# A change to a kernel

A Trainium2 kernel in raw Bass. Each change is traced through the code before it is run; then its result is given, and at the end why.

## The inputs

From the reference program:

~~~python
kernel_name = 'mk_flamingo_gated_d1_seqx_r4_4e4fe0'
~~~

The reference program's inputs, by name, type and shape:

~~~text
x: float32 [2, 1024, 256]
ctx_768: float32 [2, 64, 192]
g_xattn: float32 [1]
g_ffn: float32 [1]
L0_xattn_g_x: float32 [256]
L0_xattn_b_x: float32 [256]
L0_xattn_g_c: float32 [192]
L0_xattn_b_c: float32 [192]
L0_xattn_Wq: float32 [256, 1024]
L0_xattn_Wk: float32 [192, 1024]
L0_xattn_Wv: float32 [192, 1024]
L0_xattn_Wo: float32 [1024, 256]
L0_ffn_router_w: float32 [256, 8]
L0_ffn_router_b: float32 [8]
L0_ffn_w1: float32 [8, 256, 512]
L0_ffn_b1: float32 [8, 512]
L0_ffn_w2: float32 [8, 512, 256]
L0_ffn_b2: float32 [8, 256]
L0_ffn_sw1: float32 [2, 256, 512]
L0_ffn_sb1: float32 [2, 512]
L0_ffn_sw2: float32 [2, 512, 256]
L0_ffn_sb2: float32 [2, 256]
~~~

## The kernel

This version passes the check below. Parts that the changes do not touch are left out, as marked.

~~~python
import numpy as np
import concourse.bass as bass
from concourse import mybir
from contextlib import ExitStack
F32 = mybir.dt.float32
F32R = mybir.dt.float32r
I32 = mybir.dt.int32
U32 = mybir.dt.uint32
ALU = mybir.AluOpType
ACT = mybir.ActivationFunctionType
AX = mybir.AxisListType
P = 128
BATCH, SEQ, D = 2, 1024, 256
TOK = BATCH * SEQ
NT = TOK // P
TPB = SEQ // P
KD = D // P
H, DH, CTX, CDIM = 16, 64, 64, 192
NPAIR = H // 2
HJ = H * CTX
KC, CK = 2, CDIM // 2
E, S, HID = 8, 2, 512
HC = HID // P
SHC = S * HC
TOPK = 2
SLOT_TILES = TOK * TOPK // P + E - 1
SLOTS = SLOT_TILES * P
SUB = 256
TPS = SUB // P
NSUB = TOK // SUB
EARLY = 6
PAIRS = SHC // 2
BANK = 512
INNER = H * DH
EPS = 1e-5
SCALE = 1.0 / np.sqrt(DH)
BIAS_ROWS = E + S
GROUPS = ((0, 4), (4, NT))
LEAD = 4
ROW = D + 1
GROUP_OUT = 4
COPIES = 3
GAP = 32
def build(nc, x, ctx, g_xattn, g_ffn, g_x, b_x, g_c, b_c, Wq, Wk, Wv, Wo,
          router_w, router_b, w1, b1, w2, b2, sw1, sb1, sw2, sb2, out):
    st = ExitStack()
    with st:
        def sb(name, shape, dt=F32):
            return st.enter_context(nc.sbuf_tensor(name, shape, dt))
        def sem(name):
            return st.enter_context(nc.semaphore(name))
        psum = st.enter_context(nc.psum_tensor("psum", [P, 8 * BANK], F32))
        bank = [psum[:, i * BANK:(i + 1) * BANK] for i in range(8)]
        x_slot = nc.dram_tensor("x_slot", [SLOTS, ROW], F32, kind="Internal").ap()
        y_tok = nc.dram_tensor("y_tok", [TOPK * TOK + SLOTS, D], F32, kind="Internal").ap()
        HT_WORDS, W_WORDS, SW_WORDS = SHC * SUB, E * HC * D, S * KD * HID
        AT_X = 0
        AT_COLS = AT_X + NT * D
        AT_Y = AT_COLS + 2 * KD * SUB
        AT_YT = AT_Y + NT * ROW
        AT_W = AT_YT + KD * TOK
        AT_SW = AT_W + 2 * W_WORDS
        AT_STEP = AT_SW + 4 * SW_WORDS
        AT_W2 = AT_STEP + 2 * SUB * 2 + 2 * HT_WORDS
        END = AT_W2 + W_WORDS
        assert AT_COLS + W_WORDS <= AT_YT + EARLY * KD * SUB
        ALIGN = 32
        origin = -(-nc.sbuf_base // ALIGN) * ALIGN
        sb("mapped", [P, END])
        def at_words(name, shape, word, dt=F32):
            return nc.alloc_sbuf_tensor_at(name, shape, dt, offset=origin + 4 * word)
        def split(name, shape, hi_word, lo_word):
            return (at_words(name + "_hi", shape, hi_word, F32R), at_words(name + "_lo", shape, lo_word, F32R))
        xs_all = at_words("xs_all", [P, NT, D], AT_X)
        y_all = at_words("y_all", [P, NT, ROW], AT_Y)
        yT = at_words("yT", [P, NT, KD, P], AT_YT)
        A_WORDS = BATCH * KD * HJ
        A = split("A", [P, BATCH, KD, HJ], AT_W, AT_W + A_WORDS)
        VW = split("VW", [P, BATCH, NPAIR, D], AT_W + 2 * A_WORDS, AT_W + 3 * A_WORDS)
# ... lines 80 to 91 left out
        def row_of(word, specs):
            got = []
            for name, shape, dt in specs:
                got.append(at_words(name, shape, word, dt))
                word += int(np.prod(shape[1:]))
                word = -(-word // 8) * 8
            return got, word
# ... lines 99 to 101 left out
        (Eb0, Eb1, half_sum, zbuf, xn_raw, xn_hi, xn_lo, ybuf, yTb, pt_hi, pt_lo, vbd), scratch = row_of(AT_STEP, [
            ("Eb0", [P, H, CTX], F32), ("Eb1", [P, H, CTX], F32), ("half_sum", [P, H, CTX // 2], F32),
            ("zbuf", [P, 2, D], F32), ("xn_raw", [P, 2, KD, P], F32), ("xn_hi", [P, 2, KD, P], F32R),
            ("xn_lo", [P, 2, KD, P], F32R), ("ybuf", [P, 2, D], F32), ("yTb", [P, 2, KD, P], F32),
            ("pt_hi", [P, NPAIR, P], F32R), ("pt_lo", [P, NPAIR, P], F32R), ("vbd", [P, NPAIR, BATCH, P], F32)])
        Eb = (Eb0, Eb1)
        NVEC = SHC + 2 * KD + 2 * KC + E * HC
        PADT, PADE = NT // 2, E // 2
# ... lines 110 to 127 left out
        def shared_buffers(name, cols_at, stage_at):
            return (split(name + "_cols", [P, TPS, KD, P], cols_at, cols_at + KD * SUB),
                    at_words(name + "_stage", [P, 2, 2, SUB], stage_at),
                    split(name + "_hT", [P, SHC, SUB], stage_at + 4 * SUB, stage_at + 4 * SUB + HT_WORDS))
# ... lines 132 to 140 left out
        ident = sb("ident", [P, P])
# ... lines 142 to 147 left out
        rw_sb = sb("rw_sb", [P, KD, E])
        rb_bc = sb("rb_bc", [P, E])
# ... lines 150 to 155 left out
        mv1 = sb("mv1", [P, NT, 2])
        ve1 = sb("ve1", [P, NT])
        ra, rq, rb, r1 = (sb(n, [P, NT]) for n in ("ra", "rq", "rb", "r1"))
# ... lines 159 to 161 left out
        lg = sb("lg", [P, 2, E])
        v8, i8 = sb("v8", [P, 2, 8]), sb("i8", [P, 2, 8], U32)
        val = sb("val", [P, NT, TOPK])
        idx = sb("idx", [P, NT, TOPK])
# ... lines 166 to 176 left out
        NX = 4
# ... lines 178 to 188 left out
        st1_ready, mv1_ready, r1_step, r1_ready, tg_ready, htg_ready = (
            sem(n) for n in ("st1_ready", "mv1_ready", "r1_step", "r1_ready", "tg_ready", "htg_ready"))
        z_ready, zt_psum, xn_raw_ready, xn_hi_ready, xn_ready, s_psum, max_ready, sub_ready, exp_ready = (
            sem(n) for n in ("z_ready", "zt_psum", "xn_raw_ready", "xn_hi_ready", "xn_ready", "s_psum", "max_ready",
                             "sub_ready", "exp_ready"))
        half_ready, sum_ready, rcp_ready, p_ready, pt_psum, pt_hi_ready, pt_lo_ready, o_psum = (
            sem(n) for n in ("half_ready", "sum_ready", "rcp_ready", "p_ready", "pt_psum", "pt_hi_ready", "pt_lo_ready",
                             "o_psum"))
        x1_ready, st2_ready, mv2_ready, ve2_ready, r2_ready, y_ready, y_kept = (
            sem(n) for n in ("x1_ready", "st2_ready", "mv2_ready", "ve2_ready", "r2_ready", "y_ready", "y_kept"))
        yt_psum, yt_ready, l_psum, l_ready, val_ready, idx_ready, top_kept = (
            sem(n) for n in ("yt_psum", "yt_ready", "l_psum", "l_ready", "val_ready", "idx_ready", "top_kept"))
# ... lines 201 to 219 left out
        y_tok_tiles = y_tok[0:TOPK * TOK, :].rearrange("(k t p) d -> p k t d", k=TOPK, p=P)
        block = st.enter_context(nc.Block())
        def at(t):
            return bass.ds(t, 1)
        def peeled(t):
            return isinstance(t, int)
        STEPS = range(-LEAD, NT + 2)
        LOOP0, LOOP1 = LEAD, NT - LEAD
        VW_BANKS = (1, 6, 7)
        def attention(eng, step, before_first=None):
            for i in range(STEPS.start, LOOP0):
                if i == 0 and before_first:
                    before_first()
                step(i, i % 2, lambda t: 0 <= t < NT, i)
            with eng.Fori(0, (LOOP1 - LOOP0) // 2) as j:
                for par in range(2):
                    step(LOOP0 + par + j * 2, par, lambda t: True, None)
            for i in range(LOOP1, STEPS.stop):
                step(i, i % 2, lambda t: 0 <= t < NT, i)
        SW_PIECE = 2 * SW_WORDS // 8
        SW_STEPS = {LOOP1: (0,), LOOP1 + 1: (1,), LOOP1 + 2: (2,), LOOP1 + 3: (3,), LOOP1 + 4: (4, 5), LOOP1 + 5: (6, 7)}
        SPLIT_W1 = 2
        W1_PER = E // (EARLY - SPLIT_W1)
        def shared_early(eng, step):
            for c in range(1, SPLIT_W1):
                step(c, early, split_w1=False, more=True)
            with eng.Fori(SPLIT_W1, EARLY - 1) as c:
                step(c, early, split_w1=True, more=True)
            step(EARLY - 1, early, split_w1=True, more=False)
        ROUTED0 = 5
        ROUTED1 = SLOT_TILES - 2
        def routed(eng, step):
            for s in range(ROUTED0):
                step(s, s % 2)
            with eng.Fori(0, (ROUTED1 - ROUTED0) // 2) as j:
                for u in range(2):
                    step(j * 2 + (u + ROUTED0), (u + ROUTED0) % 2)
            for s in range(ROUTED1, SLOT_TILES):
                step(s, s % 2)
        def tiles_before(s, par):
            return (s // 2) * 16 if peeled(s) else (s - par) * 8
# ... lines 261 to 288 left out
            def load(s, par):
                sp.wait_ge(xt_lo, s - 1)
                sp.dma_start(xsl[:, par, :], x_slot_tiles[at(s)].rearrange("a p d -> p (a d)")
                             ).then_inc(xsl_loaded[par], 16)
# ... lines 293 to 309 left out
        def _(pool):
# ... lines 311 to 342 left out
            def counters_and_zeros():
                nc.gpsimd.iota(iota_e_i[:, :], [[1, E]], base=0, channel_multiplier=0).then_inc(counters, 1)
                nc.gpsimd.iota(iota_tile_i[:, :], [[P, NT]], base=0, channel_multiplier=0).then_inc(counters, 1)
                nc.gpsimd.iota(iota_slot_i[:, :], [[1, SLOT_TILES]], base=0, channel_multiplier=0).then_inc(counters, 1)
                nc.gpsimd.iota(spare[:, :], [[P, SLOT_TILES]], base=TOPK * TOK, channel_multiplier=1).then_inc(counters, 1)
                nc.gpsimd.memset(comb_cur[:, :, :], 0.0).then_inc(counters, 1)
                nc.gpsimd.memset(zero_row[:, 0:D], 0.0).then_inc(zeros_ready, 1)
                nc.gpsimd.iota(zero_row[:, D:].bitcast(I32), [[1, 1]], base=TOPK * TOK + SLOTS, channel_multiplier=0
                               ).then_inc(zeros_ready, 1)
                pool.wait_ge(kv_psum, 4)
                name_rows(0)
            def name_rows(choice):
                return nc.gpsimd.iota(y_all[:, :, D:].bitcast(I32), [[P, NT], [1, 1]], base=choice * TOK,
                                      channel_multiplier=1).then_inc(second_choice, 1)
            def step(i, par, has, fixed):
                q = 1 - par
                if has(i - 1):
                    pool.wait_ge(mv2_ready, i)
                    nc.gpsimd.tensor_tensor(ve2[:, q:q + 1], mv2[:, q, 1:2], eps_col[:, :], ALU.add).then_inc(ve2_ready, 1)
                    pool.wait_ge(ve2_ready, i)
                    nc.gpsimd.tensor_tensor(r2[:, q:q + 1], ve2[:, q:q + 1], minus_half[:, 0:1], ALU.pow
                                            ).then_inc(r2_ready, 1)
                if has(i + 1):
                    pool.wait_ge(exp_ready, i + 2)
                    if fixed is None or i >= 0:
                        pool.wait_ge(sum_ready, i + 1)
                    nc.gpsimd.tensor_tensor(half_sum[:, :, :], Eb[q][:, :, 0:CTX // 2], Eb[q][:, :, CTX // 2:], ALU.add
                                            ).then_inc(half_ready, 1)
                    pool.wait_ge(rcp_ready, i + 2)
                    nc.gpsimd.tensor_tensor(Eb[q][:, :, :], Eb[q][:, :, :],
                                            rinv[:, q, :].unsqueeze(2).broadcast_to([P, H, CTX]), ALU.mult
                                            ).then_inc(p_ready, 1)
                if has(i + 3):
                    pool.wait_ge(xn_hi_ready, i + 4)
                    nc.gpsimd.tensor_tensor(xn_lo[:, q, :, :], xn_raw[:, q, :, :], xn_hi[:, q, :, :].bitcast(F32),
                                            ALU.subtract).then_inc(xn_ready, 1)
                if has(i - 1):
                    pool.wait_ge(y_ready, i)
                    nc.gpsimd.tensor_copy(y_all[:, at(i - 1), 0:D].rearrange("p a d -> p (a d)"), ybuf[:, q, :]
                                          ).then_inc(y_kept, 1)
                if fixed in SW_STEPS:
                    for n in SW_STEPS[fixed]:
                        piece = slice(n * SW_PIECE, (n + 1) * SW_PIECE)
                        pool.wait_ge(sw_hi_ready, n + 1)
                        nc.gpsimd.tensor_tensor(sw_s[1][:, piece], sw_raw[:, piece], sw_s[0][:, piece].bitcast(F32),
                                                ALU.subtract).then_inc(sw_ready, 1)
            attention(pool, step, counters_and_zeros)
            (cols_h, cols_l), stage, (hT_h, hT_l) = early
            def columns_rest(c):
                pool.wait_ge(cols_hi, c + 1)
                nc.gpsimd.tensor_tensor(cols_l[:, :, :, :], yT[:, c * TPS:(c + 1) * TPS, :, :],
                                        cols_h[:, :, :, :].bitcast(F32), ALU.subtract).then_inc(cols_ready, 1)
            columns_rest(0)
            for j in range(PAIRS):
                pool.wait_ge(sh_hi, j + 1)
                pair = slice(2 * j, 2 * j + 2)
                nc.gpsimd.tensor_tensor(hT_l[:, pair, :], stage[:, j % 2, :, :], hT_h[:, pair, :].bitcast(F32),
                                        ALU.subtract).then_inc(sh_lo, 1)
            columns_rest(1)
            pool.wait_ge(pos_ready, 1)
            pool.wait_ge(zero_filled, 16)
            for k in range(TOPK):
                if k:
                    pool.wait_ge(scattered, 16 * NT)
                    name_rows(k)
                pool.wait_ge(second_choice, k + 1)
                for t in range(NT):
                    nc.gpsimd.indirect_dma_start(x_slot, bass.IndirectOffsetOnAxis(ap=pos[:, k, t:t + 1], axis=0),
                                                 y_all[:, t, :], None).then_inc(scattered, 16)
            for e in range(1, E, 2):
                pool.wait_ge(w2_hi_ready, e + 1)
                nc.gpsimd.tensor_tensor(w2_s[1][:, e, :, :], w2_raw[:, e, :, :], w2_s[0][:, e, :, :].bitcast(F32),
                                        ALU.subtract).then_inc(w2_pool, 1)
# ... lines 416 to 420 left out
        def _(act):
# ... lines 422 to 448 left out
            for dst, scale in ((kbd, SCALE), (vbd, 1.0)):
                for g in range(2):
                    act.wait_ge(kv_psum, n + 1)
                    src = bank[1 + n][:, :].rearrange("p (c b j) -> p c b j", c=NPAIR // 2, b=BATCH)
                    for a in range(2):
                        rows = slice(a * DH, (a + 1) * DH)
                        nc.scalar.activation(dst[rows, g * 4:(g + 1) * 4, :, a * CTX:(a + 1) * CTX], src[rows],
                                             ACT.Copy, scale=float(scale)).then_inc(kv_ready, 1)
                    n += 1
            for n in range(8):
# ... lines 459 to 463 left out
            def values_out():
                for n in range(8):
                    act.wait_ge(vw_psum, n + 1)
                    b, c = n // 4, (n % 4) * 2
                    nc.scalar.activation(VW[0][:, b, c:c + 2, :], bank[VW_BANKS[n % 3]].rearrange("p (c n) -> p c n", c=2),
                                         ACT.Copy).then_inc(vw_hi, 1)
            def step(i, par, has, fixed):
                q = 1 - par
                if has(i):
                    if fixed is None or i >= 1:
                        act.wait_ge(o_psum, i)
                    for g in range(2):
                        act.wait_ge(pt_psum, i * 2 + (g + 1))
                        last = nc.scalar.activation(pt_hi[:, g * 4:(g + 1) * 4, :],
                                                    bank[6 + g][:, :].rearrange("p (c n) -> p c n", c=4), ACT.Copy)
                    last.then_inc(pt_hi_ready, 1)
                if has(i - 1):
                    act.wait_ge(yt_psum, i)
                    if fixed is None or i >= 3:
                        act.wait_ge(l_psum, i - 2)
                    src = bank[7][:, 0:D].rearrange("p (k n) -> p k n", k=KD)
                    nc.scalar.activation(yTb[:, q, :, :], src, ACT.Copy)
                    nc.scalar.activation(yT[:, at(i - 1), :, :].rearrange("p a k n -> p (a k) n"), src, ACT.Copy
                                         ).then_inc(yt_ready, 1)
                if has(i + 3):
                    act.wait_ge(zt_psum, i + 4)
                    if fixed is None or i >= -1:
                        act.wait_ge(s_psum, i + 2)
                    for k in range(KD):
                        last = nc.scalar.activation(xn_raw[:, q, k, :], bank[0][:, k * P:(k + 1) * P], ACT.Identity,
                                                    bias=bx_col[:, k:k + 1], scale=gx_col[:, k:k + 1])
                    last.then_inc(xn_raw_ready, 1)
                    act.wait_ge(xn_raw_ready, i + 4)
                    nc.scalar.activation(xn_hi[:, q, :, :], xn_raw[:, q, :, :], ACT.Copy).then_inc(xn_hi_ready, 1)
                if has(i + 2):
                    act.wait_ge(sub_ready, i + 3)
                    nc.scalar.activation(Eb[par][:, :, :], Eb[par][:, :, :], ACT.Exp).then_inc(exp_ready, 1)
                if fixed in SW_STEPS:
                    if fixed == LOOP1:
                        act.wait_ge(ld_sw, 32)
                    for n in SW_STEPS[fixed]:
                        piece = slice(n * SW_PIECE, (n + 1) * SW_PIECE)
                        nc.scalar.activation(sw_s[0][:, piece], sw_raw[:, piece], ACT.Copy).then_inc(sw_hi_ready, 1)
            attention(act, step, values_out)
            def columns(c, buffers):
                nc.scalar.activation(buffers[0][0][:, :, :, :], yT[:, bass.ds(c * TPS, TPS), :, :], ACT.Copy
                                     ).then_inc(cols_hi, 1)
            def shared(c, buffers):
                _, stage, (hT_h, _) = buffers
                for j in range(PAIRS):
                    act.wait_ge(sh_psum, c * PAIRS + (j + 1))
                    if not (peeled(c) and c * PAIRS + j < 2):
                        act.wait_ge(sh_lo, c * PAIRS + (j - 1))
                    for u in range(2):
                        last = nc.scalar.activation(stage[:, j % 2, u, :], bank[2 + j][:, u * SUB:(u + 1) * SUB], ACT.Gelu,
                                                    bias=sb1_col[:, 2 * j + u:2 * j + u + 1])
                    last.then_inc(sh_raw, 1)
                    act.wait_ge(sh_raw, c * PAIRS + (j + 1))
                    nc.scalar.activation(hT_h[:, 2 * j:2 * j + 2, :], stage[:, j % 2, :, :], ACT.Copy).then_inc(sh_hi, 1)
            act.wait_ge(yt_ready, NT)
            columns(0, early)
            act.wait_ge(dif_ready, 1)
            nc.scalar.activation(ex[:, :], dif[:, :], ACT.Exp).then_inc(ex_ready, 1)
            act.wait_ge(y_kept, NT)
            shared(0, early)
            columns(1, early)
            def shared_step(c, buffers, split_w1, more):
                shared(c, buffers)
                if more:
                    columns(c + 1, buffers)
                if split_w1:
                    act.wait_ge(ld_w1, 16)
                    part = bass.ds((c - SPLIT_W1) * W1_PER, W1_PER)
                    nc.scalar.activation(w1_s[0][:, part, :, :], w1_raw[:, part, :, :], ACT.Copy).then_inc(w1_hi_ready, 1)
            shared_early(act, shared_step)
            def w2_round(e):
                nc.scalar.activation(w2_s[0][:, e, :, :], w2_raw[:, e, :, :], ACT.Copy).then_inc(w2_hi_ready, 1)
            def turned(s, par):
                act.wait_ge(xt_psum, s + 1)
                nc.scalar.activation(xsT_hi[:, :, :], bank[par][:, 0:D].rearrange("p (k n) -> p k n", k=KD), ACT.Copy
                                     ).then_inc(xt_hi, 1)
            def output(s, par):
                act.wait_ge(ye_psum, s + 1)
                if not peeled(s) or s >= 2:
                    act.wait_ge(y_stored[par], tiles_before(s, par))
                nc.scalar.activation(ysl[:, par, :], bank[6 + par][:, 0:D], ACT.Copy).then_inc(ye_ready, 1)
# ... lines 550 to 581 left out
        def _(pe):
# ... lines 583 to 620 left out
            def values():
                pe.wait_ge(ld_o, 16)
                for n in range(8):
                    if n >= 3:
                        pe.wait_ge(vw_lo, n - 2)
                    for u in range(2):
                        b, c = n // 4, (n % 4) * 2 + u
                        last = nc.tensor.matmul(bank[VW_BANKS[n % 3]][:, u * D:(u + 1) * D], vbd[:, c, b, :], wo_sb[:, c, :],
                                                start=True, stop=True)
                    last.then_inc(vw_psum, 1)
                pe.wait_ge(vw_lo, 8)
            def step(i, par, has, fixed):
                q = 1 - par
                if has(i):
                    pe.wait_ge(p_ready, i + 1)
                    for c in range(NPAIR):
                        last = nc.tensor.transpose(bank[6 + c // 4][:, (c % 4) * P:(c % 4 + 1) * P],
                                                   Eb[par][:, 2 * c:2 * c + 2, :].rearrange("p h j -> p (h j)"), ident[:, :])
                        if c % 4 == 3:
                            last.then_inc(pt_psum, 1)
                if has(i + 2):
                    pe.wait_ge(xn_ready, i + 3)
                    if fixed is None or i >= 0:
                        pe.wait_ge(sub_ready, i + 1)
                    b = (i + 2) // TPB
                    for g in range(2):
                        n = 0
                        for x_part, a_part in ((xn_hi, A[0]), (xn_hi, A[1]), (xn_lo, A[0])):
                            for k in range(KD):
                                last = nc.tensor.matmul(bank[2 + 2 * par + g][:, :], x_part[:, par, k, :],
                                                        a_part[:, at(b), k, g * BANK:(g + 1) * BANK
                                                               ].rearrange("p b n -> p (b n)"),
                                                        start=(n == 0), stop=(n == 3 * KD - 1))
                                n += 1
                    last.then_inc(s_psum, 1)
                if has(i - 1):
                    pe.wait_ge(y_ready, i)
                    if has(i):
                        pe.wait_ge(pt_lo_ready, i + 1)
                    for k in range(KD):
                        last = nc.tensor.transpose(bank[7][:, k * P:(k + 1) * P], ybuf[:, q, k * P:(k + 1) * P], ident[:, :])
                    last.then_inc(yt_psum, 1)
                if has(i + 3):
                    pe.wait_ge(z_ready, i + 4)
                    if fixed is None or i >= 2:
                        pe.wait_ge(l_ready, i - 1)
                    if fixed is None or i >= -2:
                        pe.wait_ge(xn_raw_ready, i + 3)
                    for k in range(KD):
                        last = nc.tensor.transpose(bank[0][:, k * P:(k + 1) * P], zbuf[:, q, k * P:(k + 1) * P], ident[:, :])
                    last.then_inc(zt_psum, 1)
                if has(i):
                    pe.wait_ge(pt_hi_ready, i + 1)
                    if fixed is None or i >= 1:
                        pe.wait_ge(x1_ready, i)
                    b = i // TPB
                    n = 0
                    for p_part, v_part in ((pt_hi, VW[0]), (pt_hi, VW[1]), (pt_lo, VW[0])):
                        if p_part is pt_lo:
                            pe.wait_ge(pt_lo_ready, i + 1)
                        for c in range(NPAIR):
                            last = nc.tensor.matmul(bank[1][:, 0:D], p_part[:, c, :],
                                                    v_part[:, at(b), c, :].rearrange("p b n -> p (b n)"),
                                                    start=(n == 0), stop=(n == 3 * NPAIR - 1))
                            n += 1
                    last.then_inc(o_psum, 1)
                if has(i - 1):
                    pe.wait_ge(yt_ready, i)
                    if has(i + 3):
                        pe.wait_ge(xn_raw_ready, i + 4)
                    if fixed is not None and i >= 2:
                        pe.wait_ge(l_ready, i - 1)
                    for k in range(KD):
                        last = nc.tensor.matmul(bank[0][:, 0:E], yTb[:, q, k, :], rw_sb[:, k, :],
                                                start=(k == 0), stop=(k == KD - 1))
                    last.then_inc(l_psum, 1)
            attention(pe, step, values)
            def hidden(c, buffers, pairs=range(PAIRS)):
                (cols_h, cols_l), _, _ = buffers
                pe.wait_ge(cols_ready, c + 1)
                for j in pairs:
                    if not peeled(c) or c >= 1:
                        pe.wait_ge(sh_raw, (c - 1) * PAIRS + (j + 1))
                    for u in range(2):
                        s, hc = (2 * j + u) // HC, (2 * j + u) % HC
                        n = 0
                        for w_part, x_part in ((sw1_s[0], cols_h), (sw1_s[1], cols_h), (sw1_s[0], cols_l)):
                            for k in range(KD):
                                last = nc.tensor.matmul(bank[2 + j][:, u * SUB:(u + 1) * SUB],
                                                        w_part[:, s, k, hc * P:(hc + 1) * P], x_part[:, :, k, :],
                                                        start=(n == 0), stop=(n == 3 * KD - 1))
                                n += 1
                    last.then_inc(sh_psum, 1)
            def project(c, buffers):
                _, _, (hT_h, hT_l) = buffers
                outs = [bank[6 + t][:, 0:D] for t in range(TPS)]
                def bias_columns():
                    pe.wait_ge(comb_ready, c + 1)
                    for t in range(TPS):
                        last = nc.tensor.transpose(bank[0][0:COPIES * GAP, t * P:(t + 1) * P], comb_cur[:, t, :], ident[:, :])
                    last.then_inc(ct_psum, 1)
                def products(j, h_part, w_parts, start=False):
                    for t in range(TPS):
                        for m in (2 * j, 2 * j + 1):
                            for w_part in w_parts:
                                nc.tensor.matmul(outs[t], h_part[:, m, t * P:(t + 1) * P], w_part[:, m, :],
                                                 start=start and m == 2 * j and w_part is w_parts[0], stop=False)
# ... lines 728 to 755 left out
            def shared_step(c, buffers, split_w1, more):
                hidden(c, buffers)
                project(c, buffers)
            shared_early(pe, shared_step)
            def turn(s, par):
                pe.wait_ge(xsl_loaded[par], tiles_before(s, par) + 16)
                if not peeled(s) or s >= 2:
                    pe.wait_ge(xt_lo, s - 1)
                for k in range(KD):
                    last = nc.tensor.transpose(bank[par][:, k * P:(k + 1) * P], xsl[:, par, k * P:(k + 1) * P], ident[:, :])
                last.then_inc(xt_psum, 1)
# ... lines 767 to 819 left out
        def _(dve):
# ... lines 821 to 834 left out
            def statistics(first, end):
                for t in range(first, end):
                    if t % (NT // NX) == 0:
                        dve.wait_ge(ld_x[t // (NT // NX)], 16)
                    nc.vector.bn_stats(st1[:, t, :], xs_all[:, t, :]).then_inc(st1_ready, 1)
                for t in range(first, end):
                    dve.wait_ge(st1_ready, t + 1)
                    nc.vector.bn_aggr(mv1[:, t, :], st1[:, t, :]).then_inc(mv1_ready, 1)
# ... lines 843 to 852 left out
            def rest():
                for n in range(8):
# ... lines 855 to 857 left out
                    nc.vector.tensor_tensor(VW[1][:, b, c:c + 2, :],
                                            bank[VW_BANKS[n % 3]].rearrange("p (c n) -> p c n", c=2),
                                            VW[0][:, b, c:c + 2, :].bitcast(F32), ALU.subtract).then_inc(vw_lo, 1)
                dve.wait_ge(ld_b2, (2 + 2 * COPIES) * 16)
                nc.vector.tensor_copy(bias_rows[:, :], b2_rows[:, :]).then_inc(b2_hi, 1)
# ... lines 863 to 866 left out
                dve.wait_ge(tg_ready, 1)
                nc.vector.tensor_scalar(half_tg[:, :], tg[:, 1:2], 1.0 / S, None, ALU.mult).then_inc(htg_ready, 1)
                dve.wait_ge(counters, 5)
                nc.vector.tensor_copy(iota_e[:, :], iota_e_i[:, :]).then_inc(htg_ready, 1)
                nc.vector.tensor_copy(iota_tile[:, :], iota_tile_i[:, :]).then_inc(htg_ready, 1)
                nc.vector.tensor_copy(iota_slot[:, :], iota_slot_i[:, :]).then_inc(htg_ready, 1)
            def alone():
                dve.wait_ge(consts, 2)
            def step(i, par, has, fixed):
                q = 1 - par
                if has(i - 1):
                    dve.wait_ge(o_psum, i)
                    row = xs_all[:, at(i - 1), :].rearrange("p a d -> p (a d)")
                    nc.vector.scalar_tensor_tensor(row, bank[1][:, 0:D], tg[:, 0:1], row, ALU.mult, ALU.add
                                                   ).then_inc(x1_ready, 1)
                    alone()
                    dve.wait_ge(x1_ready, i)
                    nc.vector.bn_stats(st2[:, q, :], row).then_inc(st2_ready, 1)
                    alone()
                    dve.wait_ge(st2_ready, i)
                    nc.vector.bn_aggr(mv2[:, q, :], st2[:, q, :]).then_inc(mv2_ready, 1)
                if has(i - 2):
                    dve.wait_ge(l_psum, i - 1)
                    nc.vector.tensor_tensor(lg[:, par, :], bank[0][:, 0:E], rb_bc[:, :], ALU.add).then_inc(l_ready, 1)
                    alone()
                    dve.wait_ge(l_ready, i - 1)
                    nc.vector.max(v8[:, par, :], lg[:, par, :]).then_inc(val_ready, 1)
                    alone()
                    dve.wait_ge(val_ready, i - 1)
                    nc.vector.max_index(i8[:, par, :], v8[:, par, :], lg[:, par, :]).then_inc(idx_ready, 1)
                    dve.wait_ge(idx_ready, i - 1)
                    nc.vector.tensor_copy(val[:, at(i - 2), :].rearrange("p a k -> p (a k)"), v8[:, par, 0:TOPK]
                                          ).then_inc(top_kept, 1)
                    nc.vector.tensor_copy(idx[:, at(i - 2), :].rearrange("p a k -> p (a k)"), i8[:, par, 0:TOPK]
                                          ).then_inc(top_kept, 1)
                if has(i):
                    dve.wait_ge(pt_psum, i * 2 + 2)
                    dve.wait_ge(pt_hi_ready, i + 1)
                    nc.vector.tensor_tensor(pt_lo[:, :, :], psum[:, 6 * BANK:8 * BANK].rearrange("p (c n) -> p c n", c=NPAIR),
                                            pt_hi[:, :, :].bitcast(F32), ALU.subtract).then_inc(pt_lo_ready, 1)
                if has(i + 1):
                    alone()
                    dve.wait_ge(half_ready, i + 2)
                    nc.vector.tensor_reduce(sm[:, q, :], half_sum[:, :, :], AX.X, ALU.add).then_inc(sum_ready, 1)
                    dve.wait_ge(sum_ready, i + 2)
                    nc.vector.reciprocal(rinv[:, q, :], sm[:, q, :]).then_inc(rcp_ready, 1)
                if has(i - 1):
                    dve.wait_ge(r2_ready, i)
                    if fixed is None or i >= 3:
                        dve.wait_ge(yt_psum, i - 2)
                        dve.wait_ge(y_kept, i - 2)
                    row = xs_all[:, at(i - 1), :].rearrange("p a d -> p (a d)")
                    nc.vector.tensor_scalar(ybuf[:, q, :], row, mv2[:, q, 0:1], r2[:, q:q + 1], ALU.subtract, ALU.mult
                                            ).then_inc(y_ready, 1)
                if has(i + 4):
                    if i + 4 == GROUPS[0][1] if fixed is not None else False:
                        dve.wait_ge(r1_ready, len(GROUPS))
                    if fixed is None or i >= -2:
                        dve.wait_ge(zt_psum, i + 3)
                    t = i + 4
                    nc.vector.tensor_scalar(zbuf[:, par, :], xs_all[:, at(t), :].rearrange("p a d -> p (a d)"),
                                            mv1[:, at(t), 0:1].rearrange("p a d -> p (a d)"), r1[:, at(t)],
                                            ALU.subtract, ALU.mult).then_inc(z_ready, 1)
                if has(i + 2):
                    dve.wait_ge(s_psum, i + 3)
                    scores = psum[:, (2 + 2 * par) * BANK:(4 + 2 * par) * BANK].rearrange("p (h j) -> p h j", h=H)
                    nc.vector.tensor_reduce(mx[:, par, :], scores, AX.X, ALU.max).then_inc(max_ready, 1)
                    dve.wait_ge(max_ready, i + 3)
                    if fixed is None or i >= 0:
                        dve.wait_ge(pt_psum, i * 2 + 2)
                    nc.vector.tensor_tensor(Eb[par][:, :, :], scores, mx[:, par, :].unsqueeze(2).broadcast_to([P, H, CTX]),
                                            ALU.subtract).then_inc(sub_ready, 1)
            attention(dve, step, rest)
            count = [0]
            def link(ins):
                count[0] += 1
                ins.then_inc(route, 1)
                dve.wait_ge(route, count[0])
            dve.wait_ge(top_kept, 2 * NT)
            dve.wait_ge(htg_ready, 4)
            nc.vector.tensor_tensor(dif[:, :], val[:, :, 1], val[:, :, 0], ALU.subtract).then_inc(dif_ready, 1)
            for k in range(TOPK):
                link(nc.vector.tensor_tensor(oh[:, k, :, :], iota_e[:, :].unsqueeze(1).broadcast_to([P, NT, E]),
                                             idx[:, :, k].unsqueeze(2).broadcast_to([P, NT, E]), ALU.is_equal))
            nc.vector.tensor_tensor(chosen[:, :, :], oh[:, 0, :, :], oh[:, 1, :, :], ALU.add).then_inc(chosen_ready, 1)
            for r in (*run_t, *run_e):
                link(nc.vector.memset(r[:, :, :] if len(r.shape) == 3 else r[:, :], 0.0))
# ... lines 954 to 999 left out
            def columns_rest(c, buffers):
                cols_h, cols_l = buffers[0]
                dve.wait_ge(cols_hi, c + 1)
                nc.vector.tensor_tensor(cols_l[:, :, :, :], yT[:, bass.ds(c * TPS, TPS), :, :],
                                        cols_h[:, :, :, :].bitcast(F32), ALU.subtract).then_inc(cols_ready, 1)
            def hidden_rest(c, j, buffers):
                _, stage, (hT_h, hT_l) = buffers
                dve.wait_ge(sh_hi, c * PAIRS + (j + 1))
                pair = slice(2 * j, 2 * j + 2)
                nc.vector.tensor_tensor(hT_l[:, pair, :], stage[:, j % 2, :, :], hT_h[:, pair, :].bitcast(F32),
                                        ALU.subtract).then_inc(sh_lo, 1)
            def bias_weights(c):
                nc.vector.tensor_copy(
                    comb_cur[:, :, :].rearrange("p t (n e) -> p t n e", n=COPIES)[:, :, :, 0:BIAS_ROWS],
                    comb[:, bass.ds(c * TPS, TPS), :].unsqueeze(2).broadcast_to([P, TPS, COPIES, BIAS_ROWS])
                    ).then_inc(comb_ready, 1)
            def bias_split(c):
                dve.wait_ge(ct_psum, c + 1)
                nc.vector.tensor_copy(bias_w[:, :], bank[0][0:COPIES * GAP, 0:SUB]).then_inc(bias_hi, 1)
                dve.wait_ge(bias_hi, c + 1)
                r = slice(GAP, 2 * GAP)
                nc.vector.tensor_tensor(bias_w[r, :], bank[0][r, 0:SUB], bias_w[r, :].bitcast(F32), ALU.subtract
                                        ).then_inc(cur_ready, 1)
            def add_shared(c, t, done):
                dve.wait_ge(acc_psum, c * TPS + (t + 1))
                row = xs_all[:, at(c * TPS + t), :].rearrange("p a d -> p (a d)")
                nc.vector.scalar_tensor_tensor(row, bank[6 + t][:, 0:D], half_tg[:, 0:1], row, ALU.mult, ALU.add
                                               ).then_inc(done, 1)
# ... lines 1028 to 1046 left out
            def turned(s, par):
                dve.wait_ge(xt_hi, s + 1)
                nc.vector.tensor_tensor(dest[:, at(s)], xsl[:, par, D:].bitcast(I32), spare[:, at(s)], ALU.min)
                nc.vector.tensor_tensor(xsT_lo[:, :, :], bank[par][:, 0:D].rearrange("p (k n) -> p k n", k=KD),
                                        xsT_hi[:, :, :].bitcast(F32), ALU.subtract).then_inc(xt_lo, 1)
            def hidden_left(s, par):
                dve.wait_ge(ht_hi, s + 1)
                nc.vector.tensor_tensor(hr_lo[:, par, :, :], hr[:, :, :], hr_hi[:, par, :, :].bitcast(F32), ALU.subtract
                                        ).then_inc(ht_lo, 1)
            def step(s, par):
                expert = dve.value_load(emap[0:1, at(s)], min_val=0, max_val=E - 1)
                if not peeled(s) or s >= 2:
                    dve.wait_ge(ht_raw, s - 1)
                nc.vector.tensor_copy(b1_cur[:, par, :], b1_col[:, bass.ds(expert * HC, HC)]).then_inc(b1_ready, 1)
                dve.wait_ge(h_psum, s + 1)
                nc.vector.tensor_copy(hs[:, :], bank[2 + par][:, :]).then_inc(h_ready, 1)
                if not peeled(s) or s + 1 < SLOT_TILES:
                    turned(s + 1, 1 - par)
                if not peeled(s) or s >= 1:
                    hidden_left(s - 1, 1 - par)
            def w2_rest(e):
                dve.wait_ge(w2_hi_ready, e + 1)
                nc.vector.tensor_tensor(w2_s[1][:, e, :, :], w2_raw[:, e, :, :], w2_s[0][:, e, :, :].bitcast(F32),
                                        ALU.subtract).then_inc(w2_dve, 1)
# ... lines 1071 to 1077 left out
            def add_routed(t):
                if t % GROUP_OUT == 0:
                    dve.wait_ge(y_loaded[t // GROUP_OUT], 16 * TOPK)
                dve.wait_ge(acc_free, min(t + 1, EARLY * TPS) + 2)
                row = xs_all[:, t, :]
                for k in range(TOPK):
                    if k:
                        dve.wait_ge(first_added, t + 1)
                    last = k == TOPK - 1 and t < LAST * TPS
                    nc.vector.scalar_tensor_tensor(row, y_got[:, k, t, :], wgt[:, k, t:t + 1], row, ALU.mult, ALU.add
                                                   ).then_inc(out_ready if last else first_added if not k else both_added, 1)
            LAST = NSUB - 1
            PER_PAIR = 2
# ... lines 1091 to 1109 left out
_INS = ['x', 'ctx_768', 'g_xattn', 'g_ffn', 'L0_xattn_g_x', 'L0_xattn_b_x', 'L0_xattn_g_c', 'L0_xattn_b_c', 'L0_xattn_Wq',
        'L0_xattn_Wk', 'L0_xattn_Wv', 'L0_xattn_Wo', 'L0_ffn_router_w', 'L0_ffn_router_b', 'L0_ffn_w1', 'L0_ffn_b1',
        'L0_ffn_w2', 'L0_ffn_b2', 'L0_ffn_sw1', 'L0_ffn_sb1', 'L0_ffn_sw2', 'L0_ffn_sb2']
def kernel(**inputs):
# ... lines 1114 to 1119 left out
    for name in _INS:
        a = _np.ascontiguousarray(inputs[name])
        arrays[f"in_{name}"] = a
        args.append(nc.dram_tensor(f"in_{name}", a.shape, _mybir.dt.from_np(a.dtype), kind="ExternalInput").ap())
    out = nc.dram_tensor("out_0", (BATCH, SEQ, D), F32, kind="ExternalOutput").ap()
# ... lines 1125 to 1128 left out
~~~

## The check

Each version is built for the chip and then run in the instruction-level simulator with its race detector on. The run must end, and the outputs must be finite and agree with the reference within bounds. A version can fail by a data race, a semaphore race, a deadlock, NaN or inf, wrong values, a read of memory that it has not written, or a refusal by the build. The simulator fills memory that was never written with NaN and refuses most reads of bytes that still belong to an earlier tile.

## Change 1, to the kernel above

~~~diff
--- before.py
+++ after.py
@@ -223,7 +223,7 @@
             return bass.ds(t, 1)
         def peeled(t):
             return isinstance(t, int)
-        STEPS = range(-LEAD, NT + 2)
+        STEPS = range(-LEAD, NT + 3)
         LOOP0, LOOP1 = LEAD, NT - LEAD
         VW_BANKS = (1, 6, 7)
         def attention(eng, step, before_first=None):
@@ -376,10 +376,6 @@
                     pool.wait_ge(xn_hi_ready, i + 4)
                     nc.gpsimd.tensor_tensor(xn_lo[:, q, :, :], xn_raw[:, q, :, :], xn_hi[:, q, :, :].bitcast(F32),
                                             ALU.subtract).then_inc(xn_ready, 1)
-                if has(i - 1):
-                    pool.wait_ge(y_ready, i)
-                    nc.gpsimd.tensor_copy(y_all[:, at(i - 1), 0:D].rearrange("p a d -> p (a d)"), ybuf[:, q, :]
-                                          ).then_inc(y_kept, 1)
                 if fixed in SW_STEPS:
                     for n in SW_STEPS[fixed]:
                         piece = slice(n * SW_PIECE, (n + 1) * SW_PIECE)
@@ -477,14 +473,6 @@
                         last = nc.scalar.activation(pt_hi[:, g * 4:(g + 1) * 4, :],
                                                     bank[6 + g][:, :].rearrange("p (c n) -> p c n", c=4), ACT.Copy)
                     last.then_inc(pt_hi_ready, 1)
-                if has(i - 1):
-                    act.wait_ge(yt_psum, i)
-                    if fixed is None or i >= 3:
-                        act.wait_ge(l_psum, i - 2)
-                    src = bank[7][:, 0:D].rearrange("p (k n) -> p k n", k=KD)
-                    nc.scalar.activation(yTb[:, q, :, :], src, ACT.Copy)
-                    nc.scalar.activation(yT[:, at(i - 1), :, :].rearrange("p a k n -> p (a k) n"), src, ACT.Copy
-                                         ).then_inc(yt_ready, 1)
                 if has(i + 3):
                     act.wait_ge(zt_psum, i + 4)
                     if fixed is None or i >= -1:
@@ -495,6 +483,22 @@
                     last.then_inc(xn_raw_ready, 1)
                     act.wait_ge(xn_raw_ready, i + 4)
                     nc.scalar.activation(xn_hi[:, q, :, :], xn_raw[:, q, :, :], ACT.Copy).then_inc(xn_hi_ready, 1)
+                if has(i - 3):
+                    act.wait_ge(idx_ready, i - 2)
+                    nc.scalar.activation(val[:, at(i - 3), :].rearrange("p a k -> p (a k)"), v8[:, q, 0:TOPK], ACT.Copy
+                                         ).then_inc(top_kept, 1)
+                    nc.scalar.activation(idx[:, at(i - 3), :].rearrange("p a k -> p (a k)"), i8[:, q, 0:TOPK], ACT.Copy
+                                         ).then_inc(top_kept, 1)
+                if has(i - 1):
+                    act.wait_ge(yt_psum, i)
+                    if fixed is None or i >= 3:
+                        act.wait_ge(l_psum, i - 2)
+                    src = bank[7][:, 0:D].rearrange("p (k n) -> p k n", k=KD)
+                    nc.scalar.activation(yTb[:, q, :, :], src, ACT.Copy)
+                    nc.scalar.activation(yT[:, at(i - 1), :, :].rearrange("p a k n -> p (a k) n"), src, ACT.Copy
+                                         ).then_inc(yt_ready, 1)
+                    nc.scalar.activation(y_all[:, at(i - 1), 0:D].rearrange("p a d -> p (a d)"), ybuf[:, q, :], ACT.Copy
+                                         ).then_inc(y_kept, 1)
                 if has(i + 2):
                     act.wait_ge(sub_ready, i + 3)
                     nc.scalar.activation(Eb[par][:, :, :], Eb[par][:, :, :], ACT.Exp).then_inc(exp_ready, 1)
@@ -638,6 +642,15 @@
                                                    Eb[par][:, 2 * c:2 * c + 2, :].rearrange("p h j -> p (h j)"), ident[:, :])
                         if c % 4 == 3:
                             last.then_inc(pt_psum, 1)
+                if has(i + 3):
+                    pe.wait_ge(z_ready, i + 4)
+                    if fixed is None or i >= 3:
+                        pe.wait_ge(l_ready, i - 2)
+                    if fixed is None or i >= -2:
+                        pe.wait_ge(xn_raw_ready, i + 3)
+                    for k in range(KD):
+                        last = nc.tensor.transpose(bank[0][:, k * P:(k + 1) * P], zbuf[:, q, k * P:(k + 1) * P], ident[:, :])
+                    last.then_inc(zt_psum, 1)
                 if has(i + 2):
                     pe.wait_ge(xn_ready, i + 3)
                     if fixed is None or i >= 0:
@@ -653,22 +666,16 @@
                                                         start=(n == 0), stop=(n == 3 * KD - 1))
                                 n += 1
                     last.then_inc(s_psum, 1)
-                if has(i - 1):
-                    pe.wait_ge(y_ready, i)
-                    if has(i):
-                        pe.wait_ge(pt_lo_ready, i + 1)
+                if has(i - 2):
+                    pe.wait_ge(yt_ready, i - 1)
+                    if has(i + 3):
+                        pe.wait_ge(xn_raw_ready, i + 4)
+                    if fixed is not None and i >= 3:
+                        pe.wait_ge(l_ready, i - 2)
                     for k in range(KD):
-                        last = nc.tensor.transpose(bank[7][:, k * P:(k + 1) * P], ybuf[:, q, k * P:(k + 1) * P], ident[:, :])
-                    last.then_inc(yt_psum, 1)
-                if has(i + 3):
-                    pe.wait_ge(z_ready, i + 4)
-                    if fixed is None or i >= 2:
-                        pe.wait_ge(l_ready, i - 1)
-                    if fixed is None or i >= -2:
-                        pe.wait_ge(xn_raw_ready, i + 3)
-                    for k in range(KD):
-                        last = nc.tensor.transpose(bank[0][:, k * P:(k + 1) * P], zbuf[:, q, k * P:(k + 1) * P], ident[:, :])
-                    last.then_inc(zt_psum, 1)
+                        last = nc.tensor.matmul(bank[0][:, 0:E], yTb[:, par, k, :], rw_sb[:, k, :],
+                                                start=(k == 0), stop=(k == KD - 1))
+                    last.then_inc(l_psum, 1)
                 if has(i):
                     pe.wait_ge(pt_hi_ready, i + 1)
                     if fixed is None or i >= 1:
@@ -685,15 +692,12 @@
                             n += 1
                     last.then_inc(o_psum, 1)
                 if has(i - 1):
-                    pe.wait_ge(yt_ready, i)
-                    if has(i + 3):
-                        pe.wait_ge(xn_raw_ready, i + 4)
-                    if fixed is not None and i >= 2:
-                        pe.wait_ge(l_ready, i - 1)
+                    pe.wait_ge(y_ready, i)
+                    if has(i):
+                        pe.wait_ge(pt_lo_ready, i + 1)
                     for k in range(KD):
-                        last = nc.tensor.matmul(bank[0][:, 0:E], yTb[:, q, k, :], rw_sb[:, k, :],
-                                                start=(k == 0), stop=(k == KD - 1))
-                    last.then_inc(l_psum, 1)
+                        last = nc.tensor.transpose(bank[7][:, k * P:(k + 1) * P], ybuf[:, q, k * P:(k + 1) * P], ident[:, :])
+                    last.then_inc(yt_psum, 1)
             attention(pe, step, values)
             def hidden(c, buffers, pairs=range(PAIRS)):
                 (cols_h, cols_l), _, _ = buffers
@@ -882,23 +886,19 @@
                     alone()
                     dve.wait_ge(x1_ready, i)
                     nc.vector.bn_stats(st2[:, q, :], row).then_inc(st2_ready, 1)
+                if has(i + 4):
+                    if i + 4 == GROUPS[0][1] if fixed is not None else False:
+                        dve.wait_ge(r1_ready, len(GROUPS))
+                    if fixed is None or i >= -2:
+                        dve.wait_ge(zt_psum, i + 3)
+                    t = i + 4
+                    nc.vector.tensor_scalar(zbuf[:, par, :], xs_all[:, at(t), :].rearrange("p a d -> p (a d)"),
+                                            mv1[:, at(t), 0:1].rearrange("p a d -> p (a d)"), r1[:, at(t)],
+                                            ALU.subtract, ALU.mult).then_inc(z_ready, 1)
+                if has(i - 1):
                     alone()
                     dve.wait_ge(st2_ready, i)
                     nc.vector.bn_aggr(mv2[:, q, :], st2[:, q, :]).then_inc(mv2_ready, 1)
-                if has(i - 2):
-                    dve.wait_ge(l_psum, i - 1)
-                    nc.vector.tensor_tensor(lg[:, par, :], bank[0][:, 0:E], rb_bc[:, :], ALU.add).then_inc(l_ready, 1)
-                    alone()
-                    dve.wait_ge(l_ready, i - 1)
-                    nc.vector.max(v8[:, par, :], lg[:, par, :]).then_inc(val_ready, 1)
-                    alone()
-                    dve.wait_ge(val_ready, i - 1)
-                    nc.vector.max_index(i8[:, par, :], v8[:, par, :], lg[:, par, :]).then_inc(idx_ready, 1)
-                    dve.wait_ge(idx_ready, i - 1)
-                    nc.vector.tensor_copy(val[:, at(i - 2), :].rearrange("p a k -> p (a k)"), v8[:, par, 0:TOPK]
-                                          ).then_inc(top_kept, 1)
-                    nc.vector.tensor_copy(idx[:, at(i - 2), :].rearrange("p a k -> p (a k)"), i8[:, par, 0:TOPK]
-                                          ).then_inc(top_kept, 1)
                 if has(i):
                     dve.wait_ge(pt_psum, i * 2 + 2)
                     dve.wait_ge(pt_hi_ready, i + 1)
@@ -918,24 +918,29 @@
                     row = xs_all[:, at(i - 1), :].rearrange("p a d -> p (a d)")
                     nc.vector.tensor_scalar(ybuf[:, q, :], row, mv2[:, q, 0:1], r2[:, q:q + 1], ALU.subtract, ALU.mult
                                             ).then_inc(y_ready, 1)
-                if has(i + 4):
-                    if i + 4 == GROUPS[0][1] if fixed is not None else False:
-                        dve.wait_ge(r1_ready, len(GROUPS))
-                    if fixed is None or i >= -2:
-                        dve.wait_ge(zt_psum, i + 3)
-                    t = i + 4
-                    nc.vector.tensor_scalar(zbuf[:, par, :], xs_all[:, at(t), :].rearrange("p a d -> p (a d)"),
-                                            mv1[:, at(t), 0:1].rearrange("p a d -> p (a d)"), r1[:, at(t)],
-                                            ALU.subtract, ALU.mult).then_inc(z_ready, 1)
                 if has(i + 2):
+                    alone()
                     dve.wait_ge(s_psum, i + 3)
                     scores = psum[:, (2 + 2 * par) * BANK:(4 + 2 * par) * BANK].rearrange("p (h j) -> p h j", h=H)
                     nc.vector.tensor_reduce(mx[:, par, :], scores, AX.X, ALU.max).then_inc(max_ready, 1)
+                if has(i - 2):
+                    if fixed is None or i >= 4:
+                        dve.wait_ge(top_kept, 2 * i - 6)
+                    dve.wait_ge(l_psum, i - 1)
+                    nc.vector.tensor_tensor(lg[:, par, :], bank[0][:, 0:E], rb_bc[:, :], ALU.add).then_inc(l_ready, 1)
+                    alone()
+                    dve.wait_ge(l_ready, i - 1)
+                    nc.vector.max(v8[:, par, :], lg[:, par, :]).then_inc(val_ready, 1)
+                if has(i + 2):
                     dve.wait_ge(max_ready, i + 3)
                     if fixed is None or i >= 0:
                         dve.wait_ge(pt_psum, i * 2 + 2)
                     nc.vector.tensor_tensor(Eb[par][:, :, :], scores, mx[:, par, :].unsqueeze(2).broadcast_to([P, H, CTX]),
                                             ALU.subtract).then_inc(sub_ready, 1)
+                if has(i - 2):
+                    alone()
+                    dve.wait_ge(val_ready, i - 1)
+                    nc.vector.max_index(i8[:, par, :], v8[:, par, :], lg[:, par, :]).then_inc(idx_ready, 1)
             attention(dve, step, rest)
             count = [0]
             def link(ins):
~~~

### Trace

1. Hunks, in order (NT = 16).
- `STEPS` ends at `NT + 3`: steps -4..18; the loop stays 4..11.
- Pool loses the `ybuf` to `y_all` copy and its `y_kept`.
- Act: the yT block moves after the `xn_hi` block, gains the `y_all` copy (`y_kept`), and a new `has(i - 3)` block copies `v8`/`i8` into `val`/`idx` (`idx_ready`, `top_kept`).
- PE: `zt` transposes (bank 0) move ahead of the scores; the logits matmul (bank 0, `yTb`) becomes tile i-2 and sits before the output product; the `ybuf` transposes (bank 7) become the last block of the step.
- DVE: `zbuf` moves before `bn_aggr`; the logits chain moves into the score block, split in three; the `val`/`idx` copies go, and a `top_kept` wait comes in.

2. `STEPS`. Act's last copies are for tile 15 at step 18, where `has(15)` holds. All other blocks are false at 18: `has(i - 2)` is tile 16. At step 17 DVE computes tile 15 and PE issues its logits. `top_kept` ends at 32, as `dve.wait_ge(top_kept, 2 * NT)` needs. `SW_STEPS` uses only 12..17, so step 18 adds nothing there.

3. `val`/`idx`. Act step i waits `idx_ready` at i-2, which DVE reaches with tile i-3 at its step i-1. That step's `par` is Act's `q`, so `v8[:, q]` is the right slot. Does DVE overwrite a slot too early? At step i it writes tile i-2 over tile i-4, after `dve.wait_ge(top_kept, 2 * i - 6)`. Tile i-4 leaves the count at 2(i-3) = 2i-6; for i = 4 that is 2, for i = 10 it is 14. The slots are safe, since Act is strict FIFO by the Trainium skill's PSUM page and the wait covers both copies. `max` comes before `max_index`, and both come after that wait. Operands are SBUF on ScalarE, which is legal.

4. `y_all` on Act. `ybuf[:, q]` of tile i-1 is read after `yt_psum` at i, and PE's transpose itself waited `y_ready` at i, so the data is there. DVE overwrites the slot two steps later after `yt_psum` and `y_kept` at i-2 in its own index: tile i-3, same slot. `y_kept` still totals 16. Pool's `name_rows` writes only column D, disjoint from 0:D.

5. Bank 0. The step-i sequence on PE is zt(i+3), scores(i+2), logits(i-2).
- zt overwrites logits of tile i-3; `l_ready` at i-2 is DVE's count after reading tile i-3. At i = 3 it is 1, tile 0.
- zt overwrites zt(i+2); `xn_raw_ready` at i+3 is Act's count for tile i+2.
- Logits overwrite zt(i+3); `xn_raw_ready` at i+4 covers that. For the tail steps 13..17 `l_ready` at i-2 is waited directly.
- DVE reads after `l_psum` at i-1, tile i-2.
All bank 0 accesses are ordered.

6. `yTb`. Act writes slot `q` for tile i-1 after `l_psum` at i-2, the logits of tile i-3 in the same slot. PE reads `yTb[:, par]` for tile i-2 after `yt_ready` at i-1; step i-1's `q` equals step i's `par`. The indices match.

7. Deadlock? At step i PE's logits need Act's yT of step i-1 and `xn_raw` of step i; Act's `xn_raw` needs zt(i+3), issued earlier in PE's step. Act's yT needs PE's final block, which needs `y_ready` at i; DVE reaches that after `rinv` and before its `l_psum` wait. `top_kept` at 2i-6 is made in Act step i-1. DVE's z(i+4) needs zt of PE step i-1. Act's `Exp` at step i needs DVE's `sub_ready` of the same step, after `l_psum`, which PE has issued without needing that `Exp`. No cycle appears. Lines of `give` and others are left out and are not relied on.

8. Bank 7. It holds pt columns for heads c = 4..7 (all 512 words) and also `bank[7][:, k * P:(k + 1) * P]` for yT (words 0..255). Before the change, PE ended each step with `pe.wait_ge(yt_ready, i)` ahead of the logits, so Act's reading of bank 7 was over before pt(i+1). That wait is now one step later, `pe.wait_ge(yt_ready, i - 1)`, and it stands after the pt block of its step. Question: what holds pt(i+1) until Act has read yT of tile i-1?

9. After the y transposes of step i, PE enters step i+1 and meets only `pe.wait_ge(p_ready, i + 1)`, that is p_ready ≥ i+2 in step-i terms. Pool reaches this count for tile i+1 in its step i, after `exp_ready` at i+2 and `rcp_ready` at i+2. `exp_ready` at i+2 is the `Exp` of tile i+1, issued in Act step i-1; it therefore covers Act's yT reading of step i-1 (tile i-2), not that of step i (tile i-1). `rcp_ready` at i+2 is DVE step i, before `ybuf` is even written (`y_ready` comes after `reciprocal`). So `p_ready` carries nothing from Act step i's reading.

10. With numbers, first trip: PE step 1 transposes `ybuf` of tile 0 into bank 7 (`yt_psum` = 1). Step 2 waits `p_ready` ≥ 3, made by Pool step 1 from the `Exp` of Act step 0 and `rcp` of DVE step 1. PE then issues transposes c = 0..3 into bank 6 and c = 4..7 into bank 7. Act step 1, woken by `yt_psum` ≥ 1, is meanwhile reading `src = bank[7][:, 0:D]` twice (`yTb`, `yT`), and only then raises `yt_ready`. Middle trip, step 8: y(7) is followed by pt(9) on `p_ready` ≥ 10, from `Exp` of Act step 7; Act's read of tile 7 is in step 8. Last such pair: step 14 then pt(15). After steps 15 and 16 no pt follows.

11. Could another wait order it indirectly? PE's waits between the read and pt(i+1) amount to none but `p_ready`; its earlier waits in step i precede the y transposes that make the data Act reads. So this is a write after read with no ordering, in one bank and on every quadrant. The Trainium skill's PSUM page states that a TensorE write and a ScalarE read on one bank × quadrant at once raise a collision, the hardware not arbitrating.

12. DVE moves. zbuf(i+4) still waits `zt_psum` at i+3, tile i+2 of the same slot. `bn_aggr` keeps `st2_ready`. `scores` is defined earlier in the same step under the same condition. These hold.

13. Forecast. Slots, counts and bank 0 close. The unordered pair is PE's pt transposes against Act's yT copy in bank 7, from step 2 on; it should be met as a data race before any value is compared.

Verdict before the run: it fails with a data race (chance of passing: 4 in 100).

### Result

The version failed with a data race.

~~~text
PsumBankConflict: PSUM bank conflict (core 0): Activation READ(psum) and the earlier PE WRITE(psum) both use PSUM bank 7, partitions 0-31, and nothing orders them: the earlier instruction is PE instruction #215 and engine Activation is only synchronized with PE instructions through #207.
Prior Instruction I-1685 :  PE Matmult out=[dt.float32@psum_set+3968:[[4096, 128], [1, 128]]] in=[dt.float32@ident_set:[[128, 128], [1, 128]], dt.float32@Eb0_74_set+896:[[1024, 128], [1, 128]]] start_tensor_calc=True stop_tensor_calc=True is_transpose=True tile_size=(128, 128) tile_position=(0, 0)  update:S[pt_psum]++1
Current Instruction I-817 : ACT Activation wait:S[yt_psum]>=1 out=[dt.float32@yTb_82_set:[[512, 128], [1, 256]]] in=[dt.float32@psum_set+3584:[[4096, 128], [1, 256]], 0, 1, 0] func=ActivationFunctionType.Copy 
~~~

## Trying a fix

Steps 8 to 10 found it. The write at 3968 is word 384 of bank 7, the c = 7 transpose from `Eb0`, step 2. The read at 3584, waiting `yt_psum` >= 1, is Act's `yTb` copy. PE #215 lies eight past #207, matching eight transposes; `yt_ready` must precede them.

~~~diff
--- before.py
+++ after.py
@@ -638,4 +638,6 @@
                 if has(i):
                     pe.wait_ge(p_ready, i + 1)
+                    if fixed is None or i >= 2:
+                        pe.wait_ge(yt_ready, i - 1)
                     for c in range(NPAIR):
                         last = nc.tensor.transpose(bank[6 + c // 4][:, (c % 4) * P:(c % 4 + 1) * P],
~~~

At step i the new wait counts Act's copies of tile i-2, made in Act step i-1 after both bank 7 reads; at step 2 the count is 1. Those copies need only PE work through step i-1, so no cycle forms. Steps 16 and 17 keep the wait before the logits. The risk is a second fault among the moved copies or in left-out lines, such as the U32 to F32 copy on Act; counts and slots otherwise close. Chance of passing: 86 in 100.

The patched version passed the check.

The pass confirms that the added wait closes the bank 7 fault; no run was made on a chip. It cures the fault but orders more than needed: the transposes for c = 0 to 3 go to bank 6, yet they too now wait for Act's copies, so that overlap is given up. The same wait just before c = 4 would also guard bank 7.

## Why change 1 failed

Before change 1, `pe.wait_ge(yt_ready, i)` at the end of PE's step kept the next step's `Eb` transposes behind Act's reads of bank 7.

The deciding rule is from the Trainium skill's PSUM page: a TensorE write and a ScalarE read in one bank × quadrant at the same time collide, disjoint columns included. On a chip the two could collide, and c = 4 and 5 could also overwrite the columns being read (not run).

The trace in hindsight. The forecast was right. Steps 8 to 10 decided it: the moved `yt_ready` wait, then `p_ready` traced back to the `Exp` of Act step 0, then the pair at step 2.

Step 1: "split in three" is false. The logits chain becomes two blocks: the `lg` sum with `max`, then `max_index`.

Step 8: "heads c = 4..7" is false. c counts head pairs, so these are heads 8 to 15.

The patched version leaves the `top_kept`, `y_kept`, bank 0 and `yTb` arrangements of steps 2 to 7 alone, and it passed. Step 4 left unchecked what orders Act's `y_all` writes before Pool's scatter, which the patched version leaves alone too.

To carry over. When a wait is moved or its count lowered in a software-pipelined step, list every later access on that engine to the bank and quadrants it guarded, disjoint columns included, and find what still orders each one after the other engine's access.
